# A change to a kernel

A Trainium2 kernel in Tile for eight cores. Each change is traced through the code before it is run; then its result is given, and at the end why.

## The inputs

From the reference program:

~~~python
kernel_name = 'mk_seq_preln_d1_jaxref_r8_37118f'
~~~

The reference program's inputs, by name, type and shape, before any split over the cores:

~~~text
L0_attn_x: bfloat16 [8, 512, 128]
L0_attn_w_q: bfloat16 [128, 1024]
L0_attn_w_kv: bfloat16 [128, 2048]
L0_attn_w_out: bfloat16 [1024, 128]
L0_attn_b_out: bfloat16 [128]
L0_attn_sort_w: bfloat16 [1, 12, 128, 64]
L0_ffn_attn_nw: bfloat16 [128]
L0_ffn_attn_nb: bfloat16 [128]
L0_ffn_wg: bfloat16 [128, 8]
L0_ffn_inter_w: bfloat16 [8, 128, 512]
L0_ffn_inter_b: bfloat16 [8, 512]
L0_ffn_output_w: bfloat16 [8, 512, 128]
L0_ffn_output_b: bfloat16 [8, 128]
L0_ffn_res_inter_w: bfloat16 [128, 512]
L0_ffn_res_inter_b: bfloat16 [512]
L0_ffn_res_output_w: bfloat16 [512, 128]
L0_ffn_res_output_b: bfloat16 [128]
L0_ffn_res_coef: bfloat16 [128, 2]
~~~

## The kernel

This version passes the check below.

~~~python
import numpy as np
import ml_dtypes
from concourse import bass, mybir
DT = mybir.dt
ACT = mybir.ActivationFunctionType
ALU = mybir.AluOpType
AX = mybir.AxisListType
ENG = mybir.EngineType
NEG = -30000.0
def input_shard_spec():
    return {"L0_attn_x": (("core_a", "core_b", "hbm"), None, None)}
def _consts():
    p = np.arange(128)
    ident = np.eye(128, dtype=np.float32)
    c = np.arange(64)
    u = (p % 32) // 8
    mask_s = np.where(((c[None, :] % 32) // 8) == u[:, None], 0.0, NEG)
    cb = c // 8
    d = cb[None, :] - u[:, None]
    mid = (d >= 0) & (d <= 2) & (c[None, :] < 48)
    first = mid & ~((p[:, None] < 32) & (c[None, :] < 8))
    last = mid & ~((p[:, None] >= 96) & (c[None, :] >= 40))
    ml = [np.where(m, 0.0, NEG) for m in (first, mid, last)]
    tri = (p[:, None] < p[None, :]).astype(np.float32)
    bf = ml_dtypes.bfloat16
    c1 = np.concatenate([ident.astype(bf).view(np.uint16), ident.astype(np.float16).view(np.uint16)], axis=1).view(bf)
    b16 = np.concatenate([-ident, mask_s] + ml + [tri, np.ones((128, 128))], axis=1).astype(bf)
    sel = np.zeros((128, 8, 128), np.float32)
    for e in range(8):
        sel[32 * (e % 4) + e, e, :] = 1.0
    bind = (p[:, None] // 8 == np.arange(16)[None, :]).astype(np.float32)
    rev = np.broadcast_to(8.0 - np.arange(8), (128, 8))
    f32 = np.concatenate([bind, rev, -np.ones((128, 128)), ident], axis=1)
    before = (np.arange(8)[None, :] < np.arange(8)[:, None]).astype(np.float32)
    return c1, b16, sel.reshape(128, 1024).astype(bf), f32.astype(np.float32), before.astype(np.float32)
def kernel(tc, ins, outs):
    nc = tc.nc
    F32, F16, BF = DT.float32, DT.float16, DT.bfloat16
    out = outs[0]
    c1_np, b16_np, sel_np, f32_np, before_np = _consts()
    c1_d = nc.inline_tensor(c1_np, name="c_c1")
    b16_d = nc.inline_tensor(b16_np, name="c_b16")
    sel_d = nc.inline_tensor(sel_np, name="c_sel")
    f32_d = nc.inline_tensor(f32_np, name="c_f32")
    bef_d = nc.inline_tensor(before_np, name="c_bef")
    pid = nc.sync.partition_id()
    with (
        tc.sbuf_pool(name="w", bufs=1) as W,
        tc.sbuf_pool(name="k", bufs=3) as K3,
        tc.psum_pool(name="ps", bufs=4) as PS,
        tc.psum_pool(name="pq", bufs=1) as PQ,
        tc.manual_schedule(engines={ENG.PE, ENG.Activation, ENG.DVE}),
    ):
        mm, act, V = nc.tensor.matmul, nc.scalar.activation, nc.vector
        def psum(shape=(128, 512), dtype=F32):
            return PS.tile(list(shape), dtype, tag="ps", name="ps")
        def quad():
            return PQ.tile([128, 4, 512], F32, tag="pq", name="pq")
        x_sb = W.tile([128, 4, 128], BF, name="x_sb")
        nc.sync.dma_start(x_sb[:], ins["L0_attn_x"][0].rearrange("(t p) d -> p t d", p=128))
        c1 = W.tile([128, 256], BF, name="c1")
        nc.scalar.dma_start(c1[:], c1_d[:, :])
        wq = W.tile([128, 1024], BF, name="wq")
        nc.sync.dma_start(wq[:], ins["L0_attn_w_q"][:, :])
        wk = W.tile([128, 1024], BF, name="wk")
        nc.scalar.dma_start(wk[:], ins["L0_attn_w_kv"][:, 0:1024])
        cf = W.tile([128, f32_np.shape[1]], F32, name="cf")
        nc.sync.dma_start(cf[:], f32_d[:, :])
        nc.scalar.preload_act_table_set("natural_log_exp_and_others")
        sw = W.tile([128, 2, 6, 64], BF, name="sw")
        sw_src = ins["L0_attn_sort_w"][0].rearrange("(q h) (s e) v -> h e s q v", h=2, s=2)
        for s in range(2):
            for h2 in range(2):
                nc.sync.dma_start(sw[h2 * 64:(h2 + 1) * 64, s], sw_src[h2, :, s])
        wv = W.tile([128, 1024], BF, name="wv")
        nc.sync.dma_start(wv[:], ins["L0_attn_w_kv"][:, 1024:2048])
        cb = W.tile([128, b16_np.shape[1]], BF, name="cb")
        nc.sync.dma_start(cb[:], b16_d[:, :])
        wo = W.tile([128, 8, 128], BF, name="wo")
        nc.sync.dma_start(wo[:], ins["L0_attn_w_out"].rearrange("(c p) d -> p c d", p=128))
        wgb = W.tile([128, 10], BF, name="wgb")
        nwb = W.tile([128, 2], BF, name="nwb")
        rbi = W.tile([128, 4], BF, name="rbi")
        bob = W.tile([128, 128], BF, name="bob")
        x32 = W.tile([128, 4, 128], F32, name="x32")
        epsb = W.tile([128, 2], F32, name="epsb")
        nc.gpsimd.memset(epsb[:, 0:1], 1e-5)
        nc.gpsimd.memset(epsb[:, 1:2], 1e-17)
        nc.gpsimd.tensor_copy(x32[:], x_sb[:])
        nc.gpsimd.dma_start(bob[:], ins["L0_attn_b_out"][:].partition_broadcast(128))
        nc.gpsimd.dma_start(wgb[:, 0:8], ins["L0_ffn_wg"][:, :])
        nc.gpsimd.dma_start(wgb[:, 8:10], ins["L0_ffn_res_coef"][:, :])
        nc.gpsimd.dma_start(nwb[:, 0:1], ins["L0_ffn_attn_nw"][:].unsqueeze(1))
        nc.gpsimd.dma_start(nwb[:, 1:2], ins["L0_ffn_attn_nb"][:].unsqueeze(1))
        nc.gpsimd.dma_start(rbi[:], ins["L0_ffn_res_inter_b"].rearrange("(c p) -> p c", p=128))
        bef = W.tile([1, 8], F32, name="bef")
        nc.sync.dma_start(bef[:], bef_d[bass.ds(pid, 1), :])
        wr1 = W.tile([128, 512], BF, name="wr1")
        nc.sync.dma_start(wr1[:], ins["L0_ffn_res_inter_w"][:, :])
        selt = W.tile([128, 8, 128], BF, name="selt")
        nc.sync.dma_start(selt[:], sel_d[:, :].rearrange("p (e m) -> p e m", e=8))
        w1 = W.tile([128, 8, 512], BF, name="w1")
        nc.sync.dma_start(w1[:], ins["L0_ffn_inter_w"].rearrange("e m i -> m e i"))
        b1 = W.tile([128, 512], BF, name="b1")
        b2 = W.tile([128, 128], BF, name="b2")
        w2 = W.tile([128, 4, 8, 128], BF, name="w2")
        w2_src = ins["L0_ffn_output_w"].rearrange("e (c p) d -> p c e d", p=128)
        for c in range(4):
            nc.sync.dma_start(w2[:, c], w2_src[:, c])
        wr2 = W.tile([128, 4, 128], BF, name="wr2")
        nc.sync.dma_start(wr2[:], ins["L0_ffn_res_output_w"].rearrange("(c p) d -> p c d", p=128))
        ident = c1[:, 0:128]
        i16 = c1[:, 128:256].bitcast(F16)
        negid = cb[:, 0:128]
        mask_s = cb[:, 128:192]
        mask_l = [cb[:, 192 + 64 * i:256 + 64 * i] for i in range(3)]
        tri = cb[:, 384:512]
        ones16 = cb[:, 512:640]
        bind = cf[:, 0:16]
        rev = cf[:, 16:24]
        neg1 = cf[:, 24:152]
        id32 = cf[:, 152:280]
        XA = W.tile([128, 13312], F16, name="XA")
        xnT = XA[:, 0:544]
        nc.gpsimd.memset(xnT[:, 0:8], 0.0)
        nc.gpsimd.memset(xnT[:, 520:544], 0.0)
        nc.gpsimd.memset(b1[:], 0.0)
        nc.gpsimd.memset(b2[:], 0.0)
        nc.sync.dma_start(b1[0:8], ins["L0_ffn_inter_b"][:, :])
        nc.sync.dma_start(b2[0:8], ins["L0_ffn_output_b"][:, :])
        nc.sync.dma_start(b2[8:9], ins["L0_ffn_res_output_b"][:].unsqueeze(0))
        fT = W.tile([128, 512], BF, name="fT")
        nc.gpsimd.memset(fT[:], 0.0)
        ohb = W.tile([128, 4, 128], BF, name="ohb")
        nc.gpsimd.memset(ohb[:], 0.0)
        nwf = W.tile([128, 2], F32, name="nwf")
        nc.gpsimd.tensor_copy(nwf[:], nwb[:])
        wg32 = W.tile([128, 10], F32, name="wg32")
        nc.gpsimd.tensor_copy(wg32[:], wgb[:])
        rbf = W.tile([128, 4], F32, name="rbf")
        nc.gpsimd.tensor_copy(rbf[:], rbi[:])
        xb32 = W.tile([128, 4, 128], F32, name="xb32")
        nc.gpsimd.tensor_tensor(xb32[:], x32[:], bob[:].unsqueeze(1).broadcast_to([128, 4, 128]), ALU.add)
        st = W.tile([128, 4, 6], F32, name="st")
        mv = W.tile([128, 4, 2], F32, name="mv")
        lnv = W.tile([128, 4], F32, name="lnv")
        rs = W.tile([128, 4], F32, name="rs")
        mr = W.tile([128, 4], F32, name="mr")
        brs = W.tile([128, 2, 4, 16], F32, name="brs")
        xn16 = W.tile([128, 4, 128], F16, name="xn16")
        for t in range(4):
            V.bn_stats(st[:, t], x_sb[:, t])
        for t in range(4):
            V.bn_aggr(mv[:, t], st[:, t])
        act(lnv[:], mv[:, :, 1], ACT.Ln, bias=epsb[:, 0:1])
        act(rs[:], lnv[:], ACT.Exp, scale=-0.5)
        for t in range(4):
            V.tensor_scalar(xn16[:, t], x_sb[:, t], mv[:, t, 0:1], rs[:, t:t + 1], ALU.subtract, ALU.mult)
        bind4 = bind.unsqueeze(1).broadcast_to([128, 4, 16])
        V.tensor_tensor(mr[:], mv[:, :, 0], rs[:], ALU.mult)
        V.tensor_tensor(brs[:, 0], bind4, rs[:].unsqueeze(2).broadcast_to([128, 4, 16]), ALU.mult)
        V.tensor_tensor(brs[:, 1], bind4, mr[:].unsqueeze(2).broadcast_to([128, 4, 16]), ALU.mult)
        wqT = W.tile([128, 8, 128], BF, name="wqT")
        wkT = W.tile([128, 8, 128], BF, name="wkT")
        ptq = psum((128, 8, 128), BF)
        for j in range(8):
            nc.tensor.transpose(ptq[:, j], wq[:, j * 128:(j + 1) * 128], ident)
        nc.scalar.copy(wqT[:], ptq[:])
        ptk = psum((128, 8, 128), BF)
        for j in range(8):
            nc.tensor.transpose(ptk[:, j], wk[:, j * 128:(j + 1) * 128], ident)
        V.tensor_copy(wkT[:], ptk[:])
        ptx = psum((128, 512), F16)
        for t in range(4):
            nc.tensor.transpose(ptx[:, t * 128:(t + 1) * 128], xn16[:, t], i16)
        V.tensor_copy(xnT[:, 8:520], ptx[:])
        xTp = W.tile([128, 8, 64], F16, name="xTp")
        nc.scalar.copy(xTp[:], ptx[:].rearrange("p (v t) -> p t v", t=8))
        xbT = W.tile([128, 64], F32, name="xbT")
        pxb = psum()
        for t in range(4):
            mm(pxb[:, t * 16:(t + 1) * 16], x32[:, t], brs[:, 0, t], start=(t == 0), stop=False, skip_group_check=True)
        mm(pxb[:, 0:64], neg1, brs[:, 1].rearrange("p t b -> p (t b)"), start=False, stop=True, skip_group_check=True)
        V.tensor_copy(xbT[:], pxb[:, 0:64])
        B32 = W.tile([128, 2, 6, 64], F32, name="B32")
        for h2 in range(2):
            pb = psum()
            rows = slice(h2 * 64, h2 * 64 + 64)
            for q in range(6):
                mm(pb[:, q * 64:(q + 1) * 64], wqT[rows, q + 2], sw[rows, 0, q], start=True, stop=False, skip_group_check=True)
                mm(pb[:, q * 64:(q + 1) * 64], wkT[rows, q + 2], sw[rows, 1, q], start=False, stop=True, skip_group_check=True)
            (V.tensor_copy if h2 else nc.scalar.copy)(B32[:, h2], pb[:, 0:384].rearrange("p (q v) -> p q v", q=6))
        A = W.tile([128, 16, 128], F16, name="A")
        Aq = A[:, :].rearrange("p (q h) d -> p q h d", h=2)
        def emit_A(g, ev):
            pa = psum()
            h2, lo = g % 2, (g // 2) * 4
            rows = slice(h2 * 64, h2 * 64 + 64)
            for j in range(4):
                mm(pa[:, j * 128:(j + 1) * 128], wqT[rows, lo + j], wkT[rows, lo + j], start=True, stop=True, skip_group_check=True)
            ev(Aq[:, lo:lo + 4, h2], pa[:].rearrange("p (j d) -> p j d", j=4))
        emit_A(0, nc.scalar.copy)
        emit_A(1, nc.scalar.copy)
        pr = psum()
        for h2 in range(2):
            mm(pr[h2 * 64:h2 * 64 + 64, 0:384], xbT[:], B32[:, h2].rearrange("p q v -> p (q v)"), start=True, stop=True)
        prv = pr[:, 0:384].rearrange("p (q v) -> p q v", q=6)
        rm = W.tile([128, 6], F32, name="rm")
        rx = W.tile([128, 6, 64], F32, name="rx")
        rr = W.tile([128, 6], F32, name="rr")
        R16 = W.tile([128, 6, 64], F16, name="R16")
        xnP = W.tile([128, 4, 128], F16, name="xnP")
        ptp = psum((128, 4, 128), F16)
        for m in range(4):
            nc.tensor.transpose(ptp[:, m], xTp[:, 2 * m:2 * m + 2].rearrange("p t v -> p (t v)"), i16)
        nc.scalar.copy(xnP[:], ptp[:])
        G = W.tile([128, 16, 512], F16, name="G")
        def emit_G(h, on_v):
            pg = psum()
            mm(pg[:], A[:, h], xnT[:, 8:520], start=True, stop=True)
            sc = 1.0 if h < 4 else 0.125
            if on_v:
                V.tensor_scalar(G[:, h], pg[:], sc, None, ALU.mult)
            else:
                act(G[:, h], pg[:], ACT.Copy, scale=sc)
        Xv = XA[:, 544:544 + 6144].rearrange("p (h u t) -> p t h u", h=12, t=8)
        def emit_Xr(half):
            for m in range(4):
                for t2 in range(2):
                    px = psum()
                    rows = slice(t2 * 64, t2 * 64 + 64)
                    mm(px[:, 0:384], xnP[rows, m], RT[rows, half * 3:half * 3 + 3].rearrange("p q u -> p (q u)"), start=True, stop=True)
                    dst = Xv[:, 2 * m + t2, half * 6:half * 6 + 6]
                    src = px[:, 0:384].rearrange("p (h u) -> p h u", h=6)
                    (V.tensor_copy if t2 else nc.scalar.copy)(dst, src)
        XT = W.tile([128, 4, 12, 128], F16, name="XT")
        def emit_XT(t):
            for k in range(2):
                pt = psum((128, 6, 128), F16)
                for j in range(6):
                    o = 544 + (6 * k + j) * 512 + t * 128
                    nc.tensor.transpose(pt[:, j], XA[:, o:o + 128], i16)
                V.tensor_copy(XT[:, t, 6 * k:6 * k + 6], pt[:])
        xs = W.tile([128, 2, 4, 128], F16, name="xs")
        def emit_xs():
            for s in range(2):
                pt = psum((128, 4, 128), F16)
                for t in range(4):
                    o = 32 * s + t * 128
                    nc.tensor.transpose(pt[:, t], xnT[:, o:o + 128], i16)
                V.tensor_copy(xs[:, s], pt[:])
        wvT = W.tile([128, 8, 128], BF, name="wvT")
        VO = W.tile([128, 16, 128], F16, name="VO")
        VOq = VO[:, :].rearrange("p (q h) d -> p q h d", h=2)
        def emit_wvT():
            pt = psum((128, 8, 128), BF)
            for j in range(8):
                nc.tensor.transpose(pt[:, j], wv[:, j * 128:(j + 1) * 128], ident)
            V.tensor_copy(wvT[:], pt[:])
        def emit_VO(g):
            pa = psum()
            h2, lo = g % 2, (g // 2) * 4
            rows = slice(h2 * 64, h2 * 64 + 64)
            for j in range(4):
                mm(pa[:, j * 128:(j + 1) * 128], wvT[rows, lo + j], wo[rows, lo + j], start=True, stop=True, skip_group_check=True)
            act(VOq[:, lo:lo + 4, h2], pa[:].rearrange("p (j d) -> p j d", j=4), ACT.Copy, scale=64.0)
        V.tensor_reduce(rm[:], prv, AX.X, ALU.max)
        V.tensor_scalar(rm[:], rm[:], 0.0, None, ALU.max)
        V.scalar_tensor_tensor(rx[:], prv, 0.0, rm[:].unsqueeze(2).broadcast_to([128, 6, 64]), ALU.max, ALU.subtract)
        act(rx[:], rx[:], ACT.Exp)
        emit_G(0, True)
        emit_G(1, False)
        emit_G(2, False)
        emit_A(2, nc.scalar.copy)
        emit_A(3, nc.scalar.copy)
        V.tensor_reduce(rr[:], rx[:], AX.X, ALU.add)
        V.reciprocal(rr[:], rr[:])
        V.tensor_tensor(R16[:], rx[:], rr[:].unsqueeze(2).broadcast_to([128, 6, 64]), ALU.mult)
        emit_G(3, False)
        RT = W.tile([128, 6, 128], F16, name="RT")
        ptr = psum((128, 6, 128), F16)
        for q in range(6):
            for t2 in range(2):
                nc.tensor.transpose(ptr[t2 * 64:t2 * 64 + 64, q], R16[:, q], i16)
        V.tensor_copy(RT[:], ptr[:])
        for h in range(4, 8):
            emit_G(h, h % 2 == 1)
        emit_Xr(0)
        x1 = W.tile([128, 4, 128], F32, name="x1")
        psv, Ps, PTs, mxs, o16s, oTs = {}, {}, {}, {}, {}, {}
        pov = {}
        GRP = ((0, 6), (6, 11), (11, 16))
        def emit_S(i):
            t, half = divmod(i, 2)
            ps = psum()
            pv = ps[:].rearrange("p (h j) -> p h j", h=8)
            psv[i] = pv
            if half == 0:
                ml = mask_l[0 if t == 0 else 2 if t == 3 else 1]
                mm(pv[:, 0:4], ident, ml.unsqueeze(1).broadcast_to([128, 4, 64]), start=True, stop=False, skip_group_check=True)
                mm(pv[:, 4:8], ident, mask_s.unsqueeze(1).broadcast_to([128, 4, 64]), start=False, stop=False, skip_group_check=True)
            else:
                mm(pv, ident, mask_s.unsqueeze(1).broadcast_to([128, 8, 64]), start=True, stop=False, skip_group_check=True)
            for hh in range(8):
                h = half * 8 + hh
                for b in range(4):
                    rows = slice(b * 32, b * 32 + 32)
                    tok = t * 128 + b * 32
                    gl = G[:, h, tok:tok + 32]
                    if h < 4:
                        mm(pv[rows, hh, 0:48], gl, xnT[:, tok:tok + 48], start=False, stop=False, skip_group_check=True)
                    else:
                        d = 536 + (h - 4) * 512
                        keys = XA[:, 8 + tok:8 + tok + 2 * d].rearrange("p (s c) -> p s c", s=2)[:, :, 0:32]
                        mm(pv[rows, hh].rearrange("p (s c) -> p s c", s=2), gl, keys, start=False, stop=False, skip_group_check=True)
        def emit_M(i):
            mxs[i] = K3.tile([128, 8], BF, name="mx")
            V.tensor_reduce(mxs[i][:], psv[i], AX.X, ALU.max)
        def emit_XE(i):
            mm(psv[i], negid, mxs[i][:].unsqueeze(2).broadcast_to([128, 8, 64]), start=False, stop=True, skip_group_check=True)
            Ps[i] = K3.tile([128, 8, 64], F16, name="P")
            act(Ps[i][:], psv[i], ACT.Exp)
        Pn = {}
        def emit_SUM(i):
            sm = K3.tile([128, 2, 8], F32, name="sm")
            V.tensor_reduce(sm[:, 0], Ps[i][:], AX.X, ALU.add)
            V.reciprocal(sm[:, 1], sm[:, 0])
            Pn[i] = K3.tile([128, 8, 64], F16, name="Pn")
            (V if i == 7 else nc.gpsimd).tensor_tensor(Pn[i][:], Ps[i][:], sm[:, 1].unsqueeze(2).broadcast_to([128, 8, 64]), ALU.mult)
        def emit_T(i):
            t, half = divmod(i, 2)
            if half == 0:
                PTs[t] = K3.tile([128, 16, 2, 32], F16, name="PT")
            V.transpose(PTs[t][:, half * 8:half * 8 + 8].rearrange("p h s q -> p (h s q)"), Pn[i][:].rearrange("p h j -> p (h j)"))
        def emit_AV(i):
            t, half = divmod(i, 2)
            PT = PTs[t]
            av = quad()
            avv = av[:, :, 0:256].rearrange("p b (h q) -> p b h q", q=32)
            B4 = [(b, slice(b * 32, b * 32 + 32)) for b in range(4)]
            if half == 0:
                for s in range(2):
                    for b, rows in B4:
                        mm(avv[:, b, 0:4], xs[rows, s, t], PT[rows, 0:4, s], start=(s == 0), stop=False, skip_group_check=True, tile_position=(b * 32, 0))
            lo = 4 if half == 0 else 0
            for b, rows in B4:
                mm(avv[:, b, lo:8], xn16[rows, t], PT[rows, half * 8 + lo:half * 8 + 8, 0], start=(half == 1), stop=False, skip_group_check=True, tile_position=(b * 32, 0))
            for hh in range(lo, 8):
                h = half * 8 + hh
                for b, rows in B4:
                    mm(avv[:, b, hh], XT[rows, t, h - 4], PT[rows, h, 1], start=False, stop=(hh == 7), skip_group_check=True, tile_position=(b * 32, 0))
            if half == 0:
                oTs[t] = K3.tile([128, 16, 4, 32], F16, name="oT")
            dst = oTs[t][:, half * 8:half * 8 + 8].rearrange("p h b q -> p b h q")
            if i == 7:
                nc.scalar.copy(dst[:, 0:2], avv[:, 0:2])
                V.tensor_copy(dst[:, 2:4], avv[:, 2:4])
            else:
                nc.scalar.copy(dst, avv)
        st2 = W.tile([128, 4, 6], F32, name="st2")
        mv2 = W.tile([128, 4, 2], F32, name="mv2")
        l2 = W.tile([128, 4, 2], F32, name="l2")
        rsz = W.tile([128, 4, 2], F32, name="rsz")
        z = W.tile([128, 4, 128], F32, name="z")
        a32 = W.tile([128, 512], F32, name="a32")
        a16 = W.tile([128, 512], BF, name="a16")
        base = W.tile([128, 4, 128], F32, name="base")
        bs = W.tile([128, 4, 2], F32, name="bs")
        lg = W.tile([128, 4, 10], F32, name="lg")
        def emit_W(t):
            pw = psum()
            for h in range(16):
                mm(pw[:, 0:128], oTs[t][:, h].rearrange("p b q -> p (b q)"), VO[:, h], start=(h == 0), stop=(h == 15))
            V.scalar_tensor_tensor(x1[:, t], pw[:, 0:128], 1.0 / 64.0, xb32[:, t], ALU.mult, ALU.add)
            V.bn_stats(st2[:, t], x1[:, t])
            V.bn_aggr(mv2[:, t], st2[:, t])
        def emit_L1(t):
            for k in range(2):
                act(l2[:, t, 1 - k:2 - k], mv2[:, t, 1:2], ACT.Ln, bias=epsb[:, 1 - k:2 - k])
            act(rsz[:, t], l2[:, t], ACT.Exp, scale=-0.5)
        def emit_Z(t, eng):
            eng.tensor_scalar(z[:, t], x1[:, t], mv2[:, t, 0:1], rsz[:, t, 1:2], ALU.subtract, ALU.mult)
        def emit_base(t):
            nc.gpsimd.tensor_scalar(bs[:, t, 0:1], rsz[:, t, 0:1], 1.0, None, ALU.add)
            nc.gpsimd.tensor_tensor(bs[:, t, 1:2], rsz[:, t, 0:1], mv2[:, t, 0:1], ALU.mult)
            nc.gpsimd.tensor_scalar(base[:, t], x1[:, t], bs[:, t, 0:1], bs[:, t, 1:2], ALU.mult, ALU.subtract)
        def emit_ZT(t):
            cols = slice(t * 128, t * 128 + 128)
            pz = psum()
            nc.tensor.transpose(pz[:, 0:128], z[:, t], id32)
            act(a32[:, cols], pz[:, 0:128], ACT.Identity, scale=nwf[:, 0:1], bias=nwf[:, 1:2])
            if t == 3:
                V.tensor_scalar(a16[:, cols], pz[:, 0:128], nwf[:, 0:1], nwf[:, 1:2], ALU.mult, ALU.add)
            else:
                nc.gpsimd.tensor_copy(a16[:, cols], a32[:, cols])
        def emit_LG(t):
            pl = psum()
            mm(pl[:, 0:10], a32[:, t * 128:(t + 1) * 128], wg32[:], start=True, stop=True)
            nc.scalar.copy(lg[:, t], pl[:, 0:10])
        emit_S(0)
        emit_M(0)
        emit_Xr(1)
        for h in range(8, 16):
            emit_G(h, h % 2 == 1)
        todo = {}
        def at(i, f, *a):
            todo.setdefault(i, []).append((f, a))
        for i in range(1, 10):
            if i <= 8:
                emit_XE(i - 1)
            if 2 <= i:
                emit_T(i - 2)
            for f, a in todo.pop(i, []):
                f(*a)
            if i < 8:
                emit_S(i)
                emit_M(i)
            if i <= 8:
                emit_SUM(i - 1)
            if i == 1:
                emit_xs()
                emit_XT(0)
                emit_wvT()
            if i in (2, 4, 6):
                emit_XT(i // 2)
            if i >= 2:
                emit_AV(i - 2)
                t, half = divmod(i - 2, 2)
                if half:
                    at(i + 1, emit_W, t)
                    at(i + 2, emit_L1, t)
                    at(i + 2, emit_Z, t, V if t >= 2 else nc.gpsimd)
                    at(i + 2, emit_base, t)
                    at(i + 3, emit_ZT, t)
                    at(i + 4, emit_LG, t)
            if i in (2, 3):
                emit_VO(2 * i - 4)
                emit_VO(2 * i - 3)
        m8 = W.tile([128, 4], F32, name="m8")
        m2 = W.tile([128, 4], F32, name="m2")
        s8 = W.tile([128, 4], F32, name="s8")
        s2 = W.tile([128, 4], F32, name="s2")
        r8 = W.tile([128, 4], F32, name="r8")
        ex = W.tile([128, 4, 10], F32, name="ex")
        oh = W.tile([128, 4, 8], F32, name="oh")
        f9 = W.tile([128, 4, 9], F32, name="f9")
        g1 = W.tile([128, 4], F32, name="g1")
        ohT = W.tile([128, 512], BF, name="ohT")
        ae = W.tile([128, 8, 512], BF, name="ae")
        g = W.tile([128, 4, 512], BF, name="g")
        rg = W.tile([128, 4, 512], BF, name="rg")
        ohv = ohb[:].rearrange("p t (r c) -> p t r c", c=32)
        def bc(a, n):
            return a.unsqueeze(2).broadcast_to([128, a.shape[1], n])
        def gate(lo, hi):
            n = hi - lo
            sl = slice(lo, hi)
            V.tensor_reduce(m8[:, sl], lg[:, sl, 0:8], AX.X, ALU.max)
            V.tensor_tensor(oh[:, sl], lg[:, sl, 0:8], bc(m8[:, sl], 8), ALU.is_equal)
            V.tensor_tensor(oh[:, sl], oh[:, sl], rev.unsqueeze(1).broadcast_to([128, n, 8]), ALU.mult)
            V.tensor_reduce(s8[:, sl], oh[:, sl], AX.X, ALU.max)
            V.tensor_tensor(ohv[:, sl, :, 0:8], oh[:, sl].unsqueeze(2).broadcast_to([128, n, 4, 8]),
                            s8[:, sl].unsqueeze(2).unsqueeze(3).broadcast_to([128, n, 4, 8]), ALU.is_equal)
            pt = psum((128, 512), BF)
            for t in range(lo, hi):
                nc.tensor.transpose(pt[:, t * 128:(t + 1) * 128], ohb[:, t], ident)
            V.tensor_copy(ohT[:, lo * 128:hi * 128], pt[:, lo * 128:hi * 128])
        L = {}
        def expand(lo, hi):
            n = (hi - lo) * 128
            cols = slice(lo * 128, hi * 128)
            for jj in range(2):
                ps = [psum(), psum()]
                for j in range(2 * jj, 2 * jj + 2):
                    rows = slice(j * 32, j * 32 + 32)
                    for r in range(2):
                        mm(ps[j % 2][:, r * n:(r + 1) * n], selt[rows, r * 4 + j], ohT[rows, cols], start=(r == 0), stop=True,
                           tile_position=(j * 32, 0), skip_group_check=True)
                for j in range(2 * jj, 2 * jj + 2):
                    aej = ae[:].rearrange("p (r j) c -> p j r c", j=4)[:, j, :, cols]
                    V.tensor_tensor(aej, ps[j % 2][:, 0:2 * n].rearrange("p (r c) -> p r c", r=2),
                                    a16[:, cols].unsqueeze(1).broadcast_to([128, 2, n]), ALU.mult)
        EORD = (0, 4, 1, 5, 2, 6, 3, 7)
        def l1(c, lo, hi, es=EORD):
            cols = slice(lo * 128, hi * 128)
            if lo == 0 and c == 0:
                L[0] = quad()
            mm(L[0][:, c, cols], b1[:, c * 128:(c + 1) * 128], ohT[:, cols], start=(lo == 0), stop=False, skip_group_check=True)
            for e in es:
                mm(L[0][:, c, cols], w1[:, e, c * 128:(c + 1) * 128], ae[:, e, cols], start=False, stop=(e == 7), skip_group_check=True)
        def run(i, skip=()):
            for f, a in todo.pop(i, []):
                f(*a)
        run(10)
        gate(0, 2)
        expand(0, 2)
        run(11)
        l1(0, 0, 2)
        run(12)
        l1(1, 0, 2)
        gate(2, 3)
        l1(2, 0, 2)
        run(13)
        l1(3, 0, 2)
        expand(2, 3)
        gate(3, 4)
        pc = psum()
        for t in range(4):
            mm(pc[:, 0:8], ones16, ohb[:, t, 0:8], start=(t == 0), stop=(t == 3))
        cnt = W.tile([1, 8], F32, name="cnt")
        nc.scalar.copy(cnt[:], pc[0:1, 0:8])
        V.tensor_tensor(m2[:], lg[:, :, 8], lg[:, :, 9], ALU.max)
        nc.gpsimd.tensor_tensor(ex[:, :, 0:8], lg[:, :, 0:8], bc(m8[:], 8), ALU.subtract)
        nc.gpsimd.tensor_tensor(ex[:, :, 8:10], lg[:, :, 8:10], bc(m2[:], 2), ALU.subtract)
        act(ex[:], ex[:], ACT.Exp)
        expand(3, 4)
        for c in range(4):
            l1(c, 2, 3)
        nc.gpsimd.tensor_copy(oh[:], ohb[:, :, 0:8])
        plc = psum()
        lv = plc[:, 0:32].rearrange("p (t e) -> p t e", e=8)
        first = True
        for t in range(4):
            for s in range(t):
                mm(lv[:, t], ones16, ohb[:, s, 0:8], start=first, stop=False, skip_group_check=True)
                first = False
            mm(lv[:, t], tri, ohb[:, t, 0:8], start=first, stop=True, skip_group_check=True)
            first = False
        for c in range(4):
            l1(c, 3, 4)
            act(g[:, c], L[0][:, c], ACT.Gelu_apprx_tanh)
        allc = W.tile([1, 8, 8], F32, name="allc")
        with tc.collective(replica_groups=[list(range(8))], shared_outs=[allc[:]], sems=1) as cc:
            (recv,) = cc.sems
            inc = cc.remote_dma_broadcast_einops(allc[:], cnt[:], remote_sem=recv, repeat="R p f -> S p R f")
            cc.wait_inc(recv, inc, acquire=[allc[:]])
        V.tensor_reduce(s8[:], ex[:, :, 0:8], AX.X, ALU.add)
        V.tensor_reduce(s2[:], ex[:, :, 8:10], AX.X, ALU.add)
        V.reciprocal(r8[:], s8[:])
        V.reciprocal(s2[:], s2[:])
        V.tensor_tensor(f9[:, :, 8], ex[:, :, 8], s2[:], ALU.mult)
        V.tensor_tensor(g1[:], ex[:, :, 9], s2[:], ALU.mult)
        V.tensor_tensor(g1[:], g1[:], r8[:], ALU.mult)
        am = W.tile([1, 8, 8], F32, name="am")
        off = W.tile([1, 8], F32, name="off")
        V.tensor_tensor(am[:], allc[:], bef[:].unsqueeze(2).broadcast_to([1, 8, 8]), ALU.mult)
        V.tensor_reduce(off[:], am[:].rearrange("p r e -> p e r"), AX.X, ALU.add, negate=True)
        def emit_R1():
            q1 = quad()
            for c in range(4):
                mm(q1[:, c], wr1[:, c * 128:(c + 1) * 128], a16[:], start=True, stop=True)
                act(rg[:, c], q1[:, c], ACT.Gelu_apprx_tanh, bias=rbf[:, c:c + 1])
        py, p2 = {}, {}
        def y(t, cs):
            tok = slice(t * 128, t * 128 + 128)
            if cs[0] == 0:
                if t in (1, 3):
                    q1 = quad()
                    py[t] = [q1[:, 0], q1[:, 1]]
                else:
                    py[t] = [psum()[:], psum()[:]]
            for c in cs:
                for eh in range(2):
                    mm(py[t][eh], g[:, c, tok], w2[:, c, eh * 4:eh * 4 + 4].rearrange("p e d -> p (e d)"), start=(c == 0), stop=(c == 3))
        ym, y2 = {}, {}
        def yr(t):
            tok = slice(t * 128, t * 128 + 128)
            p2[t] = psum()
            for c in range(4):
                mm(p2[t][:, 0:128], rg[:, c, tok], wr2[:, c], start=(c == 0), stop=(c == 3))
        def yev(t):
            ym[t] = K3.tile([128, 9, 128], BF, name="ym")
            y2[t] = K3.tile([128, 4, 128], BF, name="y2")
            for eh in range(2):
                V.tensor_tensor(ym[t][:, eh * 4:eh * 4 + 4], py[t][eh].rearrange("p (e d) -> p e d", e=4),
                                f9[:, t, eh * 4:eh * 4 + 4].unsqueeze(2).broadcast_to([128, 4, 128]), ALU.mult)
            V.tensor_tensor(y2[t][:], ym[t][:, 0:4], ym[t][:, 4:8], ALU.add)
        fin = W.tile([128, 4, 128], BF, name="fin")
        def yfin(t):
            tok = slice(t * 128, t * 128 + 128)
            act(ym[t][:, 8], p2[t][:, 0:128], ACT.Copy, scale=f9[:, t, 8:9])
            pfin = psum()
            mm(pfin[:, 0:128], fT[:, tok], b2[:], start=True, stop=False)
            for e in range(4):
                mm(pfin[:, 0:128], ident, y2[t][:, e], start=False, stop=False)
            mm(pfin[:, 0:128], ident, ym[t][:, 8], start=False, stop=True)
            V.tensor_tensor(fin[:, t], pfin[:, 0:128], base[:, t], ALU.add)
        y(0, (0, 1, 2, 3))
        mm(plc[:, 32:40], neg1[0:1, :], off[:], start=False, stop=True, skip_group_check=True)
        loc = W.tile([128, 4, 8], F32, name="loc")
        offb = W.tile([128, 8], F32, name="offb")
        V.tensor_copy(offb[:], plc[:, 32:40])
        V.tensor_tensor(loc[:], lv, offb[:].unsqueeze(1).broadcast_to([128, 4, 8]), ALU.add)
        V.tensor_tensor(loc[:], loc[:], oh[:], ALU.mult)
        V.tensor_reduce(s2[:], loc[:], AX.X, ALU.add)
        V.tensor_scalar(s2[:], s2[:], 511.5, None, ALU.is_lt)
        V.tensor_tensor(g1[:], g1[:], s2[:], ALU.mult)
        V.tensor_tensor(f9[:, :, 0:8], oh[:], bc(g1[:], 8), ALU.mult)
        emit_R1()
        yev(0)
        y(1, (0, 1, 2, 3))
        pf = psum()
        for t in range(4):
            nc.tensor.transpose(pf[0:9, t * 128:(t + 1) * 128], f9[:, t], id32)
        V.tensor_copy(fT[0:9, :], pf[0:9, :])
        yr(0)
        yr(1)
        yev(1)
        yfin(0)
        y(2, (0, 1, 2, 3))
        yr(2)
        yfin(1)
        yev(2)
        y(3, (0, 1, 2, 3))
        yr(3)
        yfin(2)
        yev(3)
        yfin(3)
        every = W.tile([128, 8, 512], BF, name="every")
        with tc.collective(replica_groups=[list(range(8))], shared_outs=[every[:]], sems=1) as cc:
            (recv,) = cc.sems
            inc = cc.remote_dma_broadcast_einops(every[:], fin[:].rearrange("p t d -> p (t d)"), remote_sem=recv, repeat="R p f -> S p R f")
            cc.wait_inc(recv, inc, acquire=[every[:]])
        nc.sync.dma_start(out.rearrange("r (t p) d -> p r t d", p=128), every[:].rearrange("p r (t d) -> p r t d", t=4))
~~~

## The check

Each version is built for the chip and then run in the instruction-level simulator with its race detector on. The run must end, and the outputs must be finite and agree with the reference within bounds. A version can fail by a data race, a semaphore race, a deadlock, NaN or inf, wrong values, a read of memory that it has not written, or a refusal by the build. The simulator fills memory that was never written with NaN and refuses most reads of bytes that still belong to an earlier tile. Tile gives a tile its slot at its first write; tiles of one tag take their slots in the order in which the code first writes them, while other ready work may be reordered; a deadlock over slots is found when the kernel is built.

## Change 1, to the kernel above

~~~diff
--- before.py
+++ after.py
@@ -48,14 +48,14 @@
         tc.sbuf_pool(name="w", bufs=1) as W,
         tc.sbuf_pool(name="k", bufs=3) as K3,
         tc.psum_pool(name="ps", bufs=4) as PS,
-        tc.psum_pool(name="pq", bufs=1) as PQ,
+        tc.psum_pool(name="pq", bufs=2) as PQ,
         tc.manual_schedule(engines={ENG.PE, ENG.Activation, ENG.DVE}),
     ):
         mm, act, V = nc.tensor.matmul, nc.scalar.activation, nc.vector
         def psum(shape=(128, 512), dtype=F32):
             return PS.tile(list(shape), dtype, tag="ps", name="ps")
-        def quad():
-            return PQ.tile([128, 4, 512], F32, tag="pq", name="pq")
+        def pair():
+            return PQ.tile([128, 2, 512], F32, tag="pq", name="pq")
         x_sb = W.tile([128, 4, 128], BF, name="x_sb")
         nc.sync.dma_start(x_sb[:], ins["L0_attn_x"][0].rearrange("(t p) d -> p t d", p=128))
         c1 = W.tile([128, 256], BF, name="c1")
@@ -215,24 +215,24 @@
             nc.tensor.transpose(ptp[:, m], xTp[:, 2 * m:2 * m + 2].rearrange("p t v -> p (t v)"), i16)
         nc.scalar.copy(xnP[:], ptp[:])
         G = W.tile([128, 16, 512], F16, name="G")
-        def emit_G(h, on_v):
-            pg = psum()
-            mm(pg[:], A[:, h], xnT[:, 8:520], start=True, stop=True)
-            sc = 1.0 if h < 4 else 0.125
+        def emit_G(k, on_v):
+            pg = pair()
+            for j in range(2):
+                mm(pg[:, j], A[:, 2 * k + j], xnT[:, 8:520], start=True, stop=True)
+            sc = 1.0 if k < 2 else 0.125
             if on_v:
-                V.tensor_scalar(G[:, h], pg[:], sc, None, ALU.mult)
+                V.tensor_scalar(G[:, 2 * k:2 * k + 2], pg[:], sc, None, ALU.mult)
             else:
-                act(G[:, h], pg[:], ACT.Copy, scale=sc)
+                act(G[:, 2 * k:2 * k + 2], pg[:], ACT.Copy, scale=sc)
         Xv = XA[:, 544:544 + 6144].rearrange("p (h u t) -> p t h u", h=12, t=8)
-        def emit_Xr(half):
-            for m in range(4):
-                for t2 in range(2):
-                    px = psum()
-                    rows = slice(t2 * 64, t2 * 64 + 64)
-                    mm(px[:, 0:384], xnP[rows, m], RT[rows, half * 3:half * 3 + 3].rearrange("p q u -> p (q u)"), start=True, stop=True)
-                    dst = Xv[:, 2 * m + t2, half * 6:half * 6 + 6]
-                    src = px[:, 0:384].rearrange("p (h u) -> p h u", h=6)
-                    (V.tensor_copy if t2 else nc.scalar.copy)(dst, src)
+        def emit_Xr(half, m, on_v):
+            px = pair()
+            for t2 in range(2):
+                rows = slice(t2 * 64, t2 * 64 + 64)
+                mm(px[:, t2, 0:384], xnP[rows, m], RT[rows, half * 3:half * 3 + 3].rearrange("p q u -> p (q u)"), start=True, stop=True)
+            dst = Xv[:, 2 * m:2 * m + 2, half * 6:half * 6 + 6]
+            src = px[:, :, 0:384].rearrange("p t (h u) -> p t h u", h=6)
+            (V.tensor_copy if on_v else nc.scalar.copy)(dst, src)
         XT = W.tile([128, 4, 12, 128], F16, name="XT")
         def emit_XT(t):
             for k in range(2):
@@ -240,7 +240,7 @@
                 for j in range(6):
                     o = 544 + (6 * k + j) * 512 + t * 128
                     nc.tensor.transpose(pt[:, j], XA[:, o:o + 128], i16)
-                V.tensor_copy(XT[:, t, 6 * k:6 * k + 6], pt[:])
+                (V.tensor_copy if k else nc.scalar.copy)(XT[:, t, 6 * k:6 * k + 6], pt[:])
         xs = W.tile([128, 2, 4, 128], F16, name="xs")
         def emit_xs():
             for s in range(2):
@@ -268,24 +268,23 @@
         V.tensor_scalar(rm[:], rm[:], 0.0, None, ALU.max)
         V.scalar_tensor_tensor(rx[:], prv, 0.0, rm[:].unsqueeze(2).broadcast_to([128, 6, 64]), ALU.max, ALU.subtract)
         act(rx[:], rx[:], ACT.Exp)
-        emit_G(0, True)
+        emit_G(0, False)
         emit_G(1, False)
-        emit_G(2, False)
         emit_A(2, nc.scalar.copy)
-        emit_A(3, nc.scalar.copy)
         V.tensor_reduce(rr[:], rx[:], AX.X, ALU.add)
         V.reciprocal(rr[:], rr[:])
         V.tensor_tensor(R16[:], rx[:], rr[:].unsqueeze(2).broadcast_to([128, 6, 64]), ALU.mult)
-        emit_G(3, False)
         RT = W.tile([128, 6, 128], F16, name="RT")
         ptr = psum((128, 6, 128), F16)
         for q in range(6):
             for t2 in range(2):
                 nc.tensor.transpose(ptr[t2 * 64:t2 * 64 + 64, q], R16[:, q], i16)
         V.tensor_copy(RT[:], ptr[:])
-        for h in range(4, 8):
-            emit_G(h, h % 2 == 1)
-        emit_Xr(0)
+        emit_A(3, V.tensor_copy)
+        emit_G(2, False)
+        emit_G(3, True)
+        for m in range(4):
+            emit_Xr(0, m, m % 2 == 1)
         x1 = W.tile([128, 4, 128], F32, name="x1")
         psv, Ps, PTs, mxs, o16s, oTs = {}, {}, {}, {}, {}, {}
         pov = {}
@@ -335,28 +334,27 @@
         def emit_AV(i):
             t, half = divmod(i, 2)
             PT = PTs[t]
-            av = quad()
-            avv = av[:, :, 0:256].rearrange("p b (h q) -> p b h q", q=32)
+            avs = [pair(), pair()]
             B4 = [(b, slice(b * 32, b * 32 + 32)) for b in range(4)]
+            def o(b, h0, h1):
+                return avs[b // 2][:, b % 2, h0 * 32:h1 * 32].rearrange("p (h q) -> p h q", q=32)
             if half == 0:
                 for s in range(2):
                     for b, rows in B4:
-                        mm(avv[:, b, 0:4], xs[rows, s, t], PT[rows, 0:4, s], start=(s == 0), stop=False, skip_group_check=True, tile_position=(b * 32, 0))
+                        mm(o(b, 0, 4), xs[rows, s, t], PT[rows, 0:4, s], start=(s == 0), stop=False, skip_group_check=True, tile_position=(b * 32, 0))
             lo = 4 if half == 0 else 0
             for b, rows in B4:
-                mm(avv[:, b, lo:8], xn16[rows, t], PT[rows, half * 8 + lo:half * 8 + 8, 0], start=(half == 1), stop=False, skip_group_check=True, tile_position=(b * 32, 0))
+                mm(o(b, lo, 8), xn16[rows, t], PT[rows, half * 8 + lo:half * 8 + 8, 0], start=(half == 1), stop=False, skip_group_check=True, tile_position=(b * 32, 0))
             for hh in range(lo, 8):
                 h = half * 8 + hh
                 for b, rows in B4:
-                    mm(avv[:, b, hh], XT[rows, t, h - 4], PT[rows, h, 1], start=False, stop=(hh == 7), skip_group_check=True, tile_position=(b * 32, 0))
+                    mm(o(b, hh, hh + 1), XT[rows, t, h - 4], PT[rows, h:h + 1, 1], start=False, stop=(hh == 7), skip_group_check=True, tile_position=(b * 32, 0))
             if half == 0:
                 oTs[t] = K3.tile([128, 16, 4, 32], F16, name="oT")
-            dst = oTs[t][:, half * 8:half * 8 + 8].rearrange("p h b q -> p b h q")
-            if i == 7:
-                nc.scalar.copy(dst[:, 0:2], avv[:, 0:2])
-                V.tensor_copy(dst[:, 2:4], avv[:, 2:4])
-            else:
-                nc.scalar.copy(dst, avv)
+            for k in range(2):
+                dst = oTs[t][:, half * 8:half * 8 + 8, 2 * k:2 * k + 2].rearrange("p h b q -> p b h q")
+                src = avs[k][:, :, 0:256].rearrange("p b (h q) -> p b h q", q=32)
+                (V.tensor_copy if i == 7 and k else nc.scalar.copy)(dst, src)
         st2 = W.tile([128, 4, 6], F32, name="st2")
         mv2 = W.tile([128, 4, 2], F32, name="mv2")
         l2 = W.tile([128, 4, 2], F32, name="l2")
@@ -399,40 +397,41 @@
             nc.scalar.copy(lg[:, t], pl[:, 0:10])
         emit_S(0)
         emit_M(0)
-        emit_Xr(1)
-        for h in range(8, 16):
-            emit_G(h, h % 2 == 1)
+        for m in range(4):
+            emit_Xr(1, m, m % 2 == 1)
+        for k in range(4, 8):
+            emit_G(k, k % 2 == 1)
         todo = {}
         def at(i, f, *a):
             todo.setdefault(i, []).append((f, a))
-        for i in range(1, 10):
-            if i <= 8:
-                emit_XE(i - 1)
-            if 2 <= i:
-                emit_T(i - 2)
+        def run(i):
             for f, a in todo.pop(i, []):
                 f(*a)
-            if i < 8:
-                emit_S(i)
-                emit_M(i)
-            if i <= 8:
-                emit_SUM(i - 1)
+        def tile_tail(t, i):
+            at(i, emit_W, t)
+            at(i + 1, emit_L1, t)
+            at(i + 1, emit_Z, t, V if t == 3 else nc.gpsimd)
+            at(i + 1, emit_base, t)
+            at(i + 2, emit_ZT, t)
+            at(i + 3, emit_LG, t)
+        for t in range(4):
+            tile_tail(t, 2 * t + 5)
+        for i in range(1, 8):
+            emit_XE(i - 1)
+            emit_S(i)
+            emit_M(i)
+            emit_SUM(i - 1)
+            if i >= 2:
+                emit_T(i - 2)
             if i == 1:
                 emit_xs()
                 emit_XT(0)
                 emit_wvT()
             if i in (2, 4, 6):
                 emit_XT(i // 2)
-            if i >= 2:
-                emit_AV(i - 2)
-                t, half = divmod(i - 2, 2)
-                if half:
-                    at(i + 1, emit_W, t)
-                    at(i + 2, emit_L1, t)
-                    at(i + 2, emit_Z, t, V if t >= 2 else nc.gpsimd)
-                    at(i + 2, emit_base, t)
-                    at(i + 3, emit_ZT, t)
-                    at(i + 4, emit_LG, t)
+            if i >= 3:
+                emit_AV(i - 3)
+            run(i)
             if i in (2, 3):
                 emit_VO(2 * i - 4)
                 emit_VO(2 * i - 3)
@@ -483,26 +482,34 @@
         EORD = (0, 4, 1, 5, 2, 6, 3, 7)
         def l1(c, lo, hi, es=EORD):
             cols = slice(lo * 128, hi * 128)
-            if lo == 0 and c == 0:
-                L[0] = quad()
-            mm(L[0][:, c, cols], b1[:, c * 128:(c + 1) * 128], ohT[:, cols], start=(lo == 0), stop=False, skip_group_check=True)
+            if lo == 0 and c % 2 == 0:
+                L[c // 2] = pair()
+            o = L[c // 2][:, c % 2, cols]
+            mm(o, b1[:, c * 128:(c + 1) * 128], ohT[:, cols], start=(lo == 0), stop=False, skip_group_check=True)
             for e in es:
-                mm(L[0][:, c, cols], w1[:, e, c * 128:(c + 1) * 128], ae[:, e, cols], start=False, stop=(e == 7), skip_group_check=True)
-        def run(i, skip=()):
-            for f, a in todo.pop(i, []):
-                f(*a)
+                mm(o, w1[:, e, c * 128:(c + 1) * 128], ae[:, e, cols], start=False, stop=(e == 7), skip_group_check=True)
+        emit_XE(7)
+        emit_T(6)
+        emit_SUM(7)
+        emit_AV(5)
+        run(8)
+        emit_T(7)
+        emit_AV(6)
+        run(9)
         run(10)
+        emit_AV(7)
         gate(0, 2)
+        run(11)
         expand(0, 2)
-        run(11)
         l1(0, 0, 2)
         run(12)
         l1(1, 0, 2)
         gate(2, 3)
         l1(2, 0, 2)
         run(13)
+        expand(2, 3)
         l1(3, 0, 2)
-        expand(2, 3)
+        run(14)
         gate(3, 4)
         pc = psum()
         for t in range(4):
@@ -528,7 +535,8 @@
             first = False
         for c in range(4):
             l1(c, 3, 4)
-            act(g[:, c], L[0][:, c], ACT.Gelu_apprx_tanh)
+        for c in range(4):
+            act(g[:, c], L[c // 2][:, c % 2], ACT.Gelu_apprx_tanh)
         allc = W.tile([1, 8, 8], F32, name="allc")
         with tc.collective(replica_groups=[list(range(8))], shared_outs=[allc[:]], sems=1) as cc:
             (recv,) = cc.sems
@@ -545,18 +553,19 @@
         off = W.tile([1, 8], F32, name="off")
         V.tensor_tensor(am[:], allc[:], bef[:].unsqueeze(2).broadcast_to([1, 8, 8]), ALU.mult)
         V.tensor_reduce(off[:], am[:].rearrange("p r e -> p e r"), AX.X, ALU.add, negate=True)
-        def emit_R1():
-            q1 = quad()
-            for c in range(4):
-                mm(q1[:, c], wr1[:, c * 128:(c + 1) * 128], a16[:], start=True, stop=True)
-                act(rg[:, c], q1[:, c], ACT.Gelu_apprx_tanh, bias=rbf[:, c:c + 1])
+        def emit_R1(k):
+            q1 = pair()
+            for c in range(2 * k, 2 * k + 2):
+                mm(q1[:, c % 2], wr1[:, c * 128:(c + 1) * 128], a16[:], start=True, stop=True)
+            for c in range(2 * k, 2 * k + 2):
+                act(rg[:, c], q1[:, c % 2], ACT.Gelu_apprx_tanh, bias=rbf[:, c:c + 1])
         py, p2 = {}, {}
         def y(t, cs):
             tok = slice(t * 128, t * 128 + 128)
             if cs[0] == 0:
-                if t in (1, 3):
-                    q1 = quad()
-                    py[t] = [q1[:, 0], q1[:, 1]]
+                if t:
+                    q1 = pair()
+                    py[t] = [q1[:, 0], q1[:, 1], q1]
                 else:
                     py[t] = [psum()[:], psum()[:]]
             for c in cs:
@@ -571,9 +580,13 @@
         def yev(t):
             ym[t] = K3.tile([128, 9, 128], BF, name="ym")
             y2[t] = K3.tile([128, 4, 128], BF, name="y2")
-            for eh in range(2):
-                V.tensor_tensor(ym[t][:, eh * 4:eh * 4 + 4], py[t][eh].rearrange("p (e d) -> p e d", e=4),
-                                f9[:, t, eh * 4:eh * 4 + 4].unsqueeze(2).broadcast_to([128, 4, 128]), ALU.mult)
+            if t:
+                V.tensor_tensor(ym[t][:, 0:8], py[t][2][:].rearrange("p k (e d) -> p (k e) d", e=4),
+                                f9[:, t, 0:8].unsqueeze(2).broadcast_to([128, 8, 128]), ALU.mult)
+            else:
+                for eh in range(2):
+                    V.tensor_tensor(ym[t][:, eh * 4:eh * 4 + 4], py[t][eh].rearrange("p (e d) -> p e d", e=4),
+                                    f9[:, t, eh * 4:eh * 4 + 4].unsqueeze(2).broadcast_to([128, 4, 128]), ALU.mult)
             V.tensor_tensor(y2[t][:], ym[t][:, 0:4], ym[t][:, 4:8], ALU.add)
         fin = W.tile([128, 4, 128], BF, name="fin")
         def yfin(t):
@@ -585,7 +598,10 @@
                 mm(pfin[:, 0:128], ident, y2[t][:, e], start=False, stop=False)
             mm(pfin[:, 0:128], ident, ym[t][:, 8], start=False, stop=True)
             V.tensor_tensor(fin[:, t], pfin[:, 0:128], base[:, t], ALU.add)
-        y(0, (0, 1, 2, 3))
+        y(0, (0, 1))
+        emit_R1(0)
+        y(0, (2, 3))
+        emit_R1(1)
         mm(plc[:, 32:40], neg1[0:1, :], off[:], start=False, stop=True, skip_group_check=True)
         loc = W.tile([128, 4, 8], F32, name="loc")
         offb = W.tile([128, 8], F32, name="offb")
@@ -596,7 +612,6 @@
         V.tensor_scalar(s2[:], s2[:], 511.5, None, ALU.is_lt)
         V.tensor_tensor(g1[:], g1[:], s2[:], ALU.mult)
         V.tensor_tensor(f9[:, :, 0:8], oh[:], bc(g1[:], 8), ALU.mult)
-        emit_R1()
         yev(0)
         y(1, (0, 1, 2, 3))
         pf = psum()
~~~

### Trace

1. Hunks in order.
 - Pools: `PQ` goes to `bufs=2`, and `quad()` [128,4,512] becomes `pair()` [128,2,512], tag "pq".
 - `emit_G(k)`: two heads per pair tile.
 - `emit_Xr(half, m, on_v)`: two `t2` halves per pair tile, one copy.
 - `emit_XT`: the copy for k=0 goes to ScalarE.
 - Startup order: `emit_A(3)` moves after `RT` with a VectorE copy; `emit_G` runs for pairs.
 - `emit_AV`: two pair tiles, two copies.
 - Main loop: AV lags by 3, and the tails are registered by `tile_tail`.
 - `l1`: `L[c // 2]`; the last XE/T/SUM/AV calls are emitted after its definition.
 - The gelu of `g` follows all `l1`.
 - `emit_R1(k)` is split and interleaved with `y(0)`; `y(1..3)` use pairs; `yev` does one multiply for t>0.

2. PSUM space. `ps` takes 4 slots of one bank each. `pq` takes 2 slots of 2×512×4 = 4096 bytes, two banks each. The sum is 4+4 = 8 banks, which is exactly the PSUM of a partition. Each matmul names one middle index, so it stays in one bank. The tile fits.

3. `emit_G`. k=0 writes heads 0,1 and k=3 writes heads 6,7. `emit_A(0)` and `emit_A(1)` fill q=0..3 for h2=0 and 1, so heads 0..7 exist. k=4..7 needs heads 8..15 from `emit_A(2)` and `emit_A(3)`, both emitted earlier. The scale `1.0 if k < 2` covers heads 0..3, as `h < 4` did. `pg[:]` and `G[:, 2*k:2*k+2]` are both [128,2,512]. One instruction spanning two PSUM banks is legal by the Trainium skill's advanced-details page, which says trn2 can read multiple banks in one instruction.

4. `emit_Xr`. For m=0, t2=0 and 1 write `px[:, 0, 0:384]` and `px[:, 1, 0:384]`. The destination `Xv[:, 0:2, half*6:half*6+6]` is [128,2,6,64]. The source `"p t (h u) -> p t h u"` is also [128,2,6,64], h outer of 64, so t=2m+t2 as before; m=3 covers t=6,7. Three free dimensions match the shape class that the AV copy already used. Is `RT` bound at the first call? `V.tensor_copy(RT[:], ptr[:])` precedes `emit_Xr(0, ...)`. `xnP` is written by a ScalarE copy earlier too.

5. S(0) needs G heads 0..7 (pairs 0..3) and learned keys 0..3, from `Xr(0)` (keys 0..5). S(1), at i=1, needs heads 8..15 and keys 4..11; `Xr(1)` and `emit_G(4..7)` sit between. Every byte read there has its writer ahead of it.

6. `ps` slots. The tile of S(i) is held until `act(Ps[i][:], psv[i], ACT.Exp)` in the next XE. Could the others starve? All others in a trip are written and evacuated singly, with three slots left; the S tile of trip i is requested after XE(i-1) has emitted its release. Fewer `ps` tiles now follow S(0) than before.

7. `pq` slots in `emit_AV`. `avs = [pair(), pair()]` takes both slots, first written by b=0 then b=2. Both are released by the two copies at the end of the same call. The next AV, or `l1(0,0,2)`, comes after these in code order, so no cycle closes on PE, ScalarE and VectorE order.

8. AV contents. `o(b, hh, hh+1)` is [128,1,32]; the moving operand `PT[rows, h:h+1, 1]` is [32,1,32]. b=0,1 use banks 0,1 of the first tile, and b=2,3 use those of the second. Do different row tiles meet in one bank? No: `avs[b // 2][:, b % 2, ...]` gives each b its own bank. Half 0 starts with s=0 on columns 0..127, clearing the bank's bits; columns 128..255 then overwrite with start=False. Half 1 starts on all 256 columns. The copies take `2*k:2*k+2` of b from `avs[k]`, so blocks 0,1 and 2,3 land correctly.

9. Loop by hand.
 - i=1: XE0, S1, M1, SUM0, xs, XT0.
 - i=2: XE1, S2, SUM1, T0, XT1, VO.
 - i=3: SUM2, T1, AV0.
 - i=4: T2, XT2, AV1.
 - i=5: AV2, then `run(5)`: W(0), after AV0 and AV1; VO is complete since i=3.
 - i=7: SUM6, T5, AV4, then ZT(0) and W(1), after AV2 and AV3.
 After the loop: XE7, T6 (Pn[6] from SUM6), SUM7, AV5, `run(8)`, T7, AV6, `run(9)` with ZT(1), W(2) (AV4, AV5 done), `run(10)` with LG(1), AV7, gate(0,2).
 `run(11)` holds ZT(2) and W(3), after AV7. No entry goes unrun: the last is LG(3) at 14, with `run(14)` present.

10. K3 rings of three. PT[3] is first written in T6, needing PT[0], last read in AV1. oT[3] is first written in AV6, needing oT[0], read by W(0) in trip 5. Pn(i) waits on T(i-3), always earlier. All rings turn over.

11. Gates. gate(0,2) reads lg 0,1, written in `run(8)` and `run(10)`. gate(2,3) follows `run(12)` with LG(2). gate(3,4) follows `run(14)` with LG(3). expand(0,2) uses a16 tiles 0,1 (ZT in 7 and 9), expand(2,3) tile 2 (11), expand(3,4) tile 3 (13).

12. `L`. L[0] is taken at l1(0,0,2) and L[1] at l1(2,0,2), both held to the gelu. Does anything request a third pair meanwhile? AV7 is earlier; gate, expand, W, ZT, LG, `pc`, `plc` use `psum()`. The next request is `emit_R1(0)`, after `act(g[:, c], L[c // 2][:, c % 2], ...)`. Each c has its own bank, started once with lo=0; later columns find clear bits and overwrite first.

13. Tail. `y(0)` holds two `ps` slots and `plc` one: three of four. R1(0) and R1(1) take both pairs, and their gelus release them; y(1) follows. yev(1) precedes y(2), and yev(2) precedes y(3). Splitting y(0) at c=2 keeps start at c=0, stop at c=3, in banks R1 does not touch. R1 reads all of `a16`, complete since `run(13)`, and `rbf`.

14. `yev` for t>0: `(k e)` merges since the k step 512 equals 4×128; the result is [128,8,128] against f9 broadcast to the same shape. One tensor input is PSUM, the other SBUF, which is within the skill's limit of one PSUM tensor input for VectorE. f9's columns are written before yev(0).

15. Other engine changes: z(2) moves to GpSimd with SBUF operands only, so its lack of PSUM access does not matter. The XT copy on ScalarE reads fp16 PSUM, as the `xnP` copy does. Collectives and semaphores keep their text, and SBUF tiles keep their sizes.

16. Weighing. No fault was followed to an end. The riskiest new access is the pair ring with both L tiles held across the gate phase; it is closed by `emit_AV(7)` coming before `l1(0, 0, 2)` and by the gelus coming before `emit_R1(0)`. The forecast is a pass, with the residual risk in slot timing.

Verdict before the run: it passes the check (chance of passing: 90 in 100).

### Result

The version passed the check.

## Why change 1 passed

A near version read memory that it had not written, or went out of bounds:

~~~text
concourse.bass_interp.WorkerFailure: Worker process crashed during simulation: 1 (exit code 1), 2 (exit code 1), 3 (exit code 1), 4 (exit code 1), 5 (exit code 1), 6 (exit code 1), 7 (exit code 1), 8 (exit code 1)
Worker 1 raised RuntimeError: Attempt to read data for sbuf tensor lg_383 (id: 70) accessed memory that's uninitialized
(The other workers' errors are in this exception's `raised`, and on stderr.)
~~~

From that version to this one:

~~~diff
--- before.py
+++ after.py
@@ -508,6 +508,7 @@
         l1(2, 0, 2)
         run(13)
+        expand(2, 3)
         l1(3, 0, 2)
-        expand(2, 3)
+        run(14)
         gate(3, 4)
         pc = psum()
~~~

The new `tile_tail` schedules tile 3 with `tile_tail(t, 2 * t + 5)`, so t=3 starts at 11: `emit_W` at 11, `emit_L1`, `emit_Z` and `emit_base` at 12, `emit_ZT` at 13, `emit_LG` at 14. Before the change the last `emit_LG` was registered at 13 (i=9, `at(i + 4, emit_LG, t)`), and `run(13)` executed it. One more slot therefore has to be drained, and the added `run(14)`, placed before `gate(3, 4)`, does that.

The rule comes from the code and the message: `todo` entries emit nothing until `run` pops them, and a read of bytes never written can be refused, as that of `lg` was. The near version differs in only two lines, the place of `expand(2, 3)` and the missing `run(14)`. Without the latter, `nc.scalar.copy(lg[:, t], pl[:, 0:10])` is never emitted for t=3. Its message says that `lg_383` was read uninitialized; the likely reader is `V.tensor_reduce(m8[:, sl], lg[:, sl, 0:8], AX.X, ALU.max)` in `gate(3, 4)`.

The moved `expand(2, 3)` writes `ae` columns 256 to 383, while `l1(3, 0, 2)` reads columns 0 to 255, so that order does not bear on `lg`.

The trace in hindsight. The forecast was right. Step 9 decided it, with "the last is LG(3) at 14, with `run(14)` present"; step 11 tied the same call to `gate(3, 4)`. Step 16 named the pair ring as the riskiest access, whereas the near run points at the deferred list; the ring's reasons still hold by the code. The result settles the slot timing that step 16 left as residual risk, and that the build accepts the two-bank evacuations. It settles nothing about the chip.

To carry over. When a change shifts the indices at which deferred work is registered, recount the last index and check that a call drains it before the first reader; here `emit_LG(3)` moved from 13 to 14, ahead of `gate(3, 4)`.
